# A change to a kernel

A Trainium2 kernel in raw Bass for eight cores. Each change is traced through the code before it is run; then its result is given, and at the end why.

## The inputs

From the reference program:

~~~python
kernel_name = 'mk_sandwich_d1_jaxref_1024_01be95'
def setup_inputs(seed: int = 0):
    np.random.seed(seed)
    _w = jnp.asarray
    def _L0_attn_setup():
        import jax, jax.numpy as jnp
        import numpy as np
        key = jax.random.key(seed)
        k1, k2, k3 = jax.random.split(key, 3)
        N, S, D = (8, 2048, 1024)
        x = jax.random.normal(k1, (N, S, D), dtype=jnp.float32)
        std = np.sqrt(2.0 / D).astype(np.float32)
        w_lhs = jax.random.normal(k2, (1, 1, D), dtype=jnp.float32) * std
        w_rhs = jax.random.normal(k3, (1, 1, D), dtype=jnp.float32) * std
        return {'x': x, 'w_lhs': w_lhs, 'w_rhs': w_rhs}
    _L0_attn_in = _L0_attn_setup()
    def _L0_ffn_setup():
        import jax, jax.numpy as jnp
        import numpy as np
        N_EXPERTS = 8
        TOP_K = 2
        D_MODEL = 1024
        HIDDEN = 4096
        ROUTED_H = 1024
        BATCH, SEQ = (2, 4096)
        key = jax.random.key(seed)
        ks = jax.random.split(key, 8)
        std = 0.02
        return {'x': jax.random.normal(ks[0], (BATCH, SEQ, D_MODEL), dtype=jnp.float32), 'w12': std * jax.random.normal(ks[1], (N_EXPERTS, 2 * ROUTED_H, D_MODEL), dtype=jnp.float32), 'w3': std * jax.random.normal(ks[2], (N_EXPERTS, D_MODEL, ROUTED_H), dtype=jnp.float32), 'shared_w1': std * jax.random.normal(ks[3], (HIDDEN, D_MODEL), dtype=jnp.float32), 'shared_w2': std * jax.random.normal(ks[4], (HIDDEN, D_MODEL), dtype=jnp.float32), 'shared_w3': std * jax.random.normal(ks[5], (D_MODEL, HIDDEN), dtype=jnp.float32), 'router_w': std * jax.random.normal(ks[6], (N_EXPERTS, D_MODEL), dtype=jnp.float32), 'expert_bias': jnp.zeros((N_EXPERTS,), dtype=jnp.float32)}
    _L0_ffn_in = _L0_ffn_setup()
    _d = {
        "L0_attn_x": _L0_attn_in["x"],
        "L0_attn_w_lhs": _L0_attn_in["w_lhs"],
        "L0_attn_w_rhs": _L0_attn_in["w_rhs"],
        "L0_ffn_w12": _L0_ffn_in["w12"],
        "L0_ffn_w3": _L0_ffn_in["w3"],
        "L0_ffn_shared_w1": _L0_ffn_in["shared_w1"],
        "L0_ffn_shared_w2": _L0_ffn_in["shared_w2"],
        "L0_ffn_shared_w3": _L0_ffn_in["shared_w3"],
        "L0_ffn_router_w": _L0_ffn_in["router_w"],
        "L0_ffn_expert_bias": _L0_ffn_in["expert_bias"],
    }
    _x0 = _d["L0_attn_x"]
    _d["L0_attn_x"] = jax.random.normal(jax.random.fold_in(jax.random.key(seed), 1), (8, 2048, 1024), dtype=_x0.dtype)
    del _x0
    return _d
~~~

## The kernel

This version passes the check below. Parts that the changes do not touch are left out, as marked.

~~~python
import numpy as np
import concourse.bass as bass
import concourse.mybir as mybir
from concourse.bass_utils import run_bass_kernel_spmd
F32 = mybir.dt.float32
BF16 = mybir.dt.bfloat16
I32 = mybir.dt.int32
U32 = mybir.dt.uint32
AX = mybir.AxisListType.X
ALU = mybir.AluOpType
ACT = mybir.ActivationFunctionType
P = 128
D = 1024
NCD = D // P
H_SH = 4096
NEXP = 8
RH = 1024
EPS = 1e-5
KB = 1024
NT = 16
T = NT * P
S_PIECES = [3, 3, 3, 3, 3, 3, 3, 3, 3, 3, 2]
UNITS = [[(0, 0), (1, 1)]] + [[(u + 1, (u + 1) % 2)] for u in range(1, 8)] + [[(9, 1), (10, 0)]]
NSU = len(UNITS)
assert sum(S_PIECES) * P == H_SH
DG = D + 2 * NEXP
NB = 16
XS_BLOCKS = NEXP * NB + 2
YS_BLOCKS = 40
NR = 4
NCST = 2 * NR * NEXP + NB + NEXP
def _act_table_idx(nc, set_name):
    from concourse.hw_specs import get_activation_tables
    for idx, name in enumerate(get_activation_tables(nc.m.arch).keys()):
        if name == set_name:
            return idx
    raise KeyError(set_name)
def build_program():
    QB = 512
    NQB = T // QB
    QT_PER_B = QB // P
    nc = bass.Bass("TRN2", target_bir_lowering=False, dynamic_dma_scratch_size=8 * KB)
    x_d = nc.dram_tensor("x", [T, D], F32, kind="ExternalInput").ap()
    wl_d = nc.dram_tensor("wl", [P, NCD], F32, kind="ExternalInput").ap()
    wr_d = nc.dram_tensor("wr", [P, NCD], F32, kind="ExternalInput").ap()
    ws_d = [nc.dram_tensor(f"ws{u}", [P, n * 3 * KB], F32, kind="ExternalInput").ap()
            for u, n in enumerate(S_PIECES)]
    we_d = nc.dram_tensor("we", [2 * NEXP, P, 12 * KB], F32, kind="ExternalInput").ap()
    rwt_d = nc.dram_tensor("rwt", [P, NCD * NEXP], F32, kind="ExternalInput").ap()
    cst_d = nc.dram_tensor("cst", [P, 3 * P + NCST], F32, kind="ExternalInput").ap()
    x2s_d = nc.dram_tensor("x2s", [T, D], F32, kind="Internal").ap()
    xs_d = nc.dram_tensor("xs", [XS_BLOCKS * P, DG // 2], I32, kind="Internal").ap()
    ys_d = nc.dram_tensor("ys", [YS_BLOCKS * P, D], F32, kind="Internal").ap()
    out_d = nc.dram_tensor("out", [T, D], F32, kind="ExternalOutput").ap()
    ARENA_B = 215 * KB
    _arena = nc.alloc_sbuf_tensor("arena0", [P, ARENA_B], mybir.dt.uint8)
    SB_BASE = nc.lookup_mloc(_arena).addr
    def sb_at(name, shape, dtype, off):
        fb = int(np.prod(shape[1:])) * mybir.dt.size(dtype)
        assert 0 <= off and off + fb <= ARENA_B, (name, off)
        return nc.alloc_sbuf_tensor_at(name, shape, dtype, offset=SB_BASE + off)
    a_fm = sb_at("afm", [P, NCD, T], BF16, 0)
    n1_fm = sb_at("n1fm", [P, NCD, T], BF16, 32 * KB)
    n1_tm = [sb_at(f"n1tm{i}", [P, D], BF16, (68 + 2 * i) * KB) for i in range(NT)]
    P_T = [sb_at(f"pt{b}", [P, NT, QB], BF16, (100 + 16 * b) * KB) for b in range(NQB)]
    x_off = [164, 168, 172, 192, 148, 152, 156, 160]
    x_r = [sb_at(f"xr{b}", [P, D], F32, o * KB) for b, o in enumerate(x_off)]
    sq = [sb_at(f"sq{b}", [P, NCD, P], BF16, (176 + 2 * b) * KB) for b in range(2)]
    lnb = [sb_at(f"lnb{b}", [1, 512], F32, o * KB) for b, o in enumerate((180, 182))]
    negb_row = sb_at("negb", [1, T], BF16, 184 * KB)
    zrow = sb_at("zrow", [P, DG // 2], I32, 188 * KB)
    n2_t = sb_at("n2fm", [P, NCD, T], BF16, 0)
    n2_fm = [n2_t[:, c, :] for c in range(NCD)]
    x2t = [sb_at(f"x2t{b}", [P, D], F32, (176 + 4 * b) * KB) for b in range(2)]
    n2_off = [184 * KB, 184 * KB + 2 * DG, 206 * KB] + [100 * KB + 2 * DG * b for b in range(7)]
    n2_buf = [0, 1, 2, 3, 4, 5, 6, 7, 8, 9, 0, 1, 3, 4, 5, 6]
    n2tm = [sb_at(f"n2tm{b}", [P, DG], BF16, o) for b, o in enumerate(n2_off)]
    s_off = [32 * KB, 50 * KB]
    e_off = [68 * KB, 92 * KB]
    s_all = [[sb_at(f"sall_{b}_{n}", [P, n * 3, KB], BF16, s_off[b]) for n in (2, 3)] for b in range(2)]
    s_w12 = [[s_all[b][n - 2][:, 0:2 * n, :].rearrange("p (n k) (c q) -> p n k c q", k=2, q=P)
              for n in (2, 3)] for b in range(2)]
    s_w3 = [[s_all[b][n - 2][:, 2 * n:3 * n, :] for n in (2, 3)] for b in range(2)]
    e_all = [sb_at(f"eall_{h}", [P, 12, KB], BF16, e_off[h]) for h in range(2)]
    e_w12 = [e_all[h][:, 0:8, :].rearrange("p (k c2) (c1 q) -> p k (c2 c1) q", k=2, q=512) for h in range(2)]
    e_w3 = [e_all[h][:, 8:12, :] for h in range(2)]
    acc = [sb_at(f"acc{i}", [P, D], F32, (116 + 4 * i) * KB) for i in range(NT)]
    ffn_off = [180 * KB]
    def sb_ffn(name, shape, dtype):
        o = ffn_off[0]
        ffn_off[0] += (int(np.prod(shape[1:])) * mybir.dt.size(dtype) + 63) // 64 * 64
        return sb_at(name, shape, dtype, o)
    xT = sb_ffn("xT", [P, NCD, P], BF16)
    xst = sb_ffn("xst", [P, DG], BF16)
    G = sb_ffn("G", [P, D], BF16)
    GT = sb_ffn("GT", [P, NCD, P], BF16)
    sg = [sb_ffn(f"sg{b}", [P, 512], F32) for b in range(2)]
    ysb = sb_ffn("ysb", [P, D], F32)
    SG_off = ffn_off[0]
    SG = [[sb_ffn(f"SG{b}_{j}", [P, 512], BF16) for j in range(6)] for b in range(2)]
    SG_end = ffn_off[0]
    rprod, rhot = (sb_at(n, [P, P], F32, (193 * KB + i * 512)) for i, n in enumerate(("rprod", "rhot")))
    NX2 = 4
    x2r = [sb_at(f"x2r{b}", [P, D], F32, (92 + 4 * b) * KB) for b in range(NX2)]
    osb = [sb_at(f"osb{b}", [P, D], F32, (108 + 4 * b) * KB) for b in range(2)]
    pp = SG_off
    def sb_seq(name, shape, dtype):
        nonlocal pp
        t = sb_at(name, shape, dtype, pp)
        fb = int(np.prod(shape[1:])) * mybir.dt.size(dtype)
        pp += (fb + 63) // 64 * 64
        return t
    wlv = sb_seq("wlv", [P, NCD], F32)
    wrv = sb_seq("wrv", [P, NCD], F32)
    wprod = sb_seq("wprod", [P, NCD], F32)
    tinyv = sb_seq("tinyv", [P, 1], F32)
    zf = sb_seq("zf", [P, P], F32)
    mv1 = sb_seq("mv1", [P, 2 * NT], F32)
    ve1, r1, nm1 = (sb_seq(n, [P, NT], F32) for n in ("ve1", "r1", "nm1"))
    assert pp <= 206 * KB and 206 * KB + 2 * DG <= SG_end
    pp = SG_end
    mhalf = sb_seq("mhalf", [P, 1], F32)
    onesb = sb_seq("onesb", [P, P], BF16)
    idnb = sb_seq("idnb", [P, P], BF16)
    ltri = sb_seq("ltri", [P, P], BF16)
    rwt_sb = sb_seq("rwt", [P, NCD, NEXP], BF16)
    RC = NR * NEXP
    csts = sb_seq("csts", [P, NCST], F32)
    biasr, iotaE, thr, base0 = (csts[:, 0:RC], csts[:, RC:2 * RC], csts[:, 2 * RC:2 * RC + NB],
                                csts[:, 2 * RC + NB:NCST])
    sc, vsc, mx8, ixf, E1, E2, tmp, prod = (
        sb_seq(n, [P, RC], F32) for n in ("sc", "vsc", "mx8", "ixf", "E1", "E2", "tmp", "prod"))
    ix8 = sb_seq("ix8", [P, RC], U32)
    M = sb_seq("M", [P, RC], BF16)
    base, cnt8, nb8, inc8, st8, one8, delta = (
        sb_seq(n, [P, NEXP], F32) for n in ("base", "cnt8", "nb8", "inc8", "st8", "one8", "delta"))
    slot = [sb_seq(f"slot{k}", [P, NT], F32) for k in range(2)]
    eF = [sb_seq(f"eF{k}", [P, NT], F32) for k in range(2)]
    idy = [sb_seq(f"idy{k}", [P, NT], U32) for k in range(2)]
    idx = [sb_seq(f"idx{k}", [P, NT], U32) for k in range(2)]
    gate = sb_seq("gate", [P, NEXP], F32)
    gs_i = sb_seq("gs_i", [P, NEXP], I32)
    ge_i = sb_seq("ge_i", [P, NEXP], I32)
    gap_i = sb_seq("gap_i", [P, NEXP], I32)
    shift = sb_seq("shift", [P, NT], F32)
    mvy, mv2 = (sb_seq(n, [P, 2 * NT], F32) for n in ("mvy", "mv2"))
    vey, ry, d2y, ve2, r2, nm2, den = (
        sb_seq(n, [P, NT], F32) for n in ("vey", "ry", "d2y", "ve2", "r2", "nm2", "den"))
    bns = [sb_seq(f"bns{b}", [P, 12], F32) for b in range(2)]
    mv, vpe, rstd, nmr, bnst = mv2, ve2, r2, nm2, bns
    assert pp <= ARENA_B, f"persist overflow {pp}"
    class Ps:
        def __init__(self):
            self.gs = []
        def alloc(self, name, shape, dtype=F32):
            g = nc.psum_tensor(name, shape, dtype)
            h = g.__enter__()
            self.gs.append(g)
            return h
        def close(self):
            for g in reversed(self.gs):
                g.__exit__(None, None, None)
            self.gs = []
# ... lines 164 to 186 left out
    def mksem(name):
        g = nc.semaphore(name)
        h = g.__enter__()
        sem_guards.append(g)
        return h
    names = ("s_c s_w s_cg s_z x20 x21 "
             "pe act dve pool ws0 ws1 we0 we1 "
             "yg0 yg1 yg2 yg3 yk0 yk1 yk2 yk3 xr0 xr1 xr2 xr3 os0 os1 "
             "cr_ha cr_hb cr_h1a cr_h2a cr_h1b cr_h2b cr_sa cr_sb cr_tp cr_gt cr_o cr_of "
             "cr_xp cr_xT cr_xl cr_xf cr_y cr_ys").split()
    names += [f"xl{i}" for i in range(8)]
    names += [f"sct{i}" for i in range(len(n2tm))]
    S = {n: mksem(n) for n in names}
    cnt = {n: 0 for n in names}
    _sem_name = {id(S[n]): n for n in names}
    def inc(s, n=1):
        cnt[_sem_name[id(s)]] += n
        return cnt[_sem_name[id(s)]]
    def cur(s):
        return cnt[_sem_name[id(s)]]
    ops = {"sync": [], "gpsimd": [], "tensor": [], "scalar": [], "vector": []}
    def E(eng, fn, drain=False):
        ops[eng].append((fn, drain))
    def W(eng, s, v):
        E(eng, lambda e, s=s, v=v: e.wait_ge(s, v))
    def dma(eng, out_ap, in_ap, s):
        v = inc(s, 16)
        E(eng, lambda e, o=out_ap, i=in_ap, ss=s: e.dma_start(out=o, in_=i).then_inc(ss, 16))
        return v
    x_tiled = x_d.rearrange("(n p) d -> n p d", p=P)
    x2s_tiled = x2s_d.rearrange("(n p) d -> n p d", p=P)
    xs_z = xs_d.rearrange("(n p) d -> p n d", p=P)
    ys_z = ys_d.rearrange("(n p) (a d) -> p n a d", p=P, d=P)
    out_tiled = out_d.rearrange("(n p) d -> n p d", p=P)
    TBL_LNEXP = _act_table_idx(nc, "natural_log_exp_and_others")
    TBL_SIG = _act_table_idx(nc, "sigmoid_and_others")
    TBL_SILU = _act_table_idx(nc, "silu_and_others")
    def load_table(idx):
        E("scalar", lambda e, idx=idx: e.add_instruction(
            mybir.InstLoadActFuncSet(name=nc.get_next_instruction_name(),
                                     act_func_set_id=idx, ins=[], outs=[])))
    load_table(TBL_LNEXP)
    waited = {}
    def wt(eng, tok):
        if tok is None:
            return
        if tok[0] == "dec":
            E(eng, lambda e: e.wait_ge(S[tok[1]], tok[2]).then_inc(S[tok[1]], -tok[2]))
        elif tok[0] == "peek":
            W(eng, S[tok[1]], tok[2])
        elif waited.get((eng, tok[0]), 0) < tok[1]:
            waited[(eng, tok[0])] = tok[1]
            W(eng, S[tok[0]], tok[1])
    def put(eng, fn, sem, drain=False):
        v = inc(S[sem])
        E(eng, lambda e: fn(e).then_inc(S[sem], 1), drain)
        return (sem, v)
    def give(eng, fn, sem):
        E(eng, lambda e: fn(e).then_inc(S[sem], 1))
    def credit(eng, sem, n=1):
        E(eng, lambda e: e.sem_inc(S[sem], n))
    def mm(out, lhsT, rhs, start, stop):
        return lambda e: e.matmul(out, lhsT, rhs, start=start, stop=stop, skip_group_check=True)
    def load(eng, out, in_, sem):
        return (sem, dma(eng, out, in_, S[sem]))
    def load_s_piece(p):
        n, sl = S_PIECES[p], slot_of[p]
        dma("gpsimd", s_all[sl][n - 2][:, 0:2 * n, :],
            ws_d[p][:, 0:n * 2 * KB].rearrange("p (a b) -> p a b", b=KB), S[f"ws{sl}"])
        dma("gpsimd", s_all[sl][n - 2][:, 2 * n:3 * n, :],
            ws_d[p][:, n * 2 * KB:n * 3 * KB].rearrange("p (a b) -> p a b", b=KB), S[f"ws{sl}"])
        s_loaded[p] = (f"ws{sl}", cur(S[f"ws{sl}"]))
    def load_e_half(k, h):
        for q in range(3):
            dma("gpsimd", e_all[h][:, 4 * q:4 * q + 4, :],
                we_d[2 * k + h, :, 4 * q * KB:(4 * q + 4) * KB].rearrange("p (a b) -> p a b", b=KB),
                S[f"we{h}"])
        e_loaded[(k, h)] = (f"we{h}", cur(S[f"we{h}"]))
    s_loaded, e_loaded = {}, {}
    slot_of = {p: sl for unit in UNITS for p, sl in unit}
    tiles_of = [[(p, sl, j) for p, sl in unit for j in range(S_PIECES[p])] for unit in UNITS]
    def V(fn, drain=True):
        E("vector", fn, drain)
    NXB = len(x_r)
    x_free, x_tok = {}, {}
    def x_load(n, buf):
        wt("sync", x_free.get(buf))
        x_tok[n] = load("sync", x_r[buf][:], x_tiled[n % NT], f"xl{buf}")
    load_table(TBL_LNEXP)
# ... lines 276 to 282 left out
        c_tok = load("sync", t_[:], o_, "s_c")
    for t_, o_ in ((idnb[:], cst_d[:, P:2 * P]), (onesb[:], cst_d[:, 0:P]), (ltri[:], cst_d[:, 2 * P:3 * P]),
                   (rwt_sb[:].rearrange("p c e -> p (c e)"), rwt_d[:, :])):
        cg_tok = load("gpsimd", t_, o_, "s_cg")
    E("vector", lambda e: e.memset(mhalf[:], -0.5))
    E("vector", lambda e: e.memset(tinyv[:], 1e-30))
    E("vector", lambda e: e.memset(zrow[:], 0))
    z_tok = put("vector", lambda e: e.memset(zf[:], 0.0), "dve")
    wt("gpsimd", z_tok)
    wt("scalar", z_tok)
    wt("tensor", cg_tok)
    def moments(src, i, mv_):
        b = i % 2
        V(lambda e: e.bn_stats(bns[b][:, 0:6], src[:, 0:512]), False)
        V(lambda e: e.bn_stats(bns[b][:, 6:12], src[:, 512:1024]))
        V(lambda e: e.bn_aggr(mv_[:, 2 * i:2 * i + 2], bns[b][:]))
    def rsqrt(i, r_, ve_, tok):
        wt("gpsimd", tok)
        return put("gpsimd", lambda e: e.tensor_tensor(r_[:, i:i + 1], ve_[:, i:i + 1], mhalf[:], ALU.pow), "pool")
    r1_tok, n1_tok, tp_tok, n1f_tok, af_tok, sq_tok, brow_tok = {}, {}, {}, {}, {}, {}, {}
    negb_tok, brow_free, lnb_free = {}, {}, {}
# ... lines 304 to 307 left out
    def tile(i):
        return slice(i * P, (i + 1) * P)
    def ln1_stats(i):
        wt("vector", x_tok[i])
        moments(x_r[i % NXB], i, mv1)
        t = put("vector", lambda e: e.tensor_scalar(
            ve1[:, i:i + 1], mv1[:, 2 * i + 1:2 * i + 2], float(EPS), None, ALU.add), "dve")
        r1_tok[i] = rsqrt(i, r1, ve1, t)
    def ln1_apply(i):
        wt("vector", r1_tok[i])
        t = put("vector", lambda e: e.tensor_scalar(
            nm1[:, i:i + 1], mv1[:, 2 * i:2 * i + 1], r1[:, i:i + 1], -1.0, ALU.mult, ALU.mult), "dve")
        wt("scalar", x_tok[i])
        wt("scalar", t)
# ... lines 322 to 325 left out
    def ln1_T(i):
        wt("tensor", n1_tok[i])
        wt("tensor", n1f_tok.get(i - 2))
        for c in range(NCD):
            f = lambda e, c=c: e.transpose(tp[i % 2][:, c, :], n1_tm[i][:, c * P:(c + 1) * P], idnb[:])
            if c == NCD - 1:
                tp_tok[i] = put("tensor", f, "pe")
            else:
                E("tensor", f)
    def ln1_fm(i):
        wt("scalar", tp_tok[i])
        n1f_tok[i] = put("scalar", lambda e: e.activation(n1_fm[:, :, tile(i)], tp[i % 2][:], ACT.Copy), "act")
# ... lines 338 to 370 left out
    def scores(b, it):
        k = ng[0] % 4
        ng[0] += 1
        q = slice(b * QB, (b + 1) * QB)
        wt("tensor", n1f_tok[QT_PER_B * b + QT_PER_B - 1])
        wt("tensor", af_tok[it])
        wt("tensor", stp_free.get(k))
        for c in range(NCD):
            E("tensor", mm(stp[k][:], a_fm[:, c, tile(it)], n1_fm[:, c, q], c == 0, False))
        wt("tensor", negb_tok[b])
        mm_s[0] = put("tensor", mm(stp[k][:], onesb[0:1, :], negb_row[:, q], False, True), "pe")
        to_exp.append((b, it, k, mm_s[0]))
    to_exp = []
    def exps():
        while to_exp:
            exp1(*to_exp.pop(0))
    def exp1(b, it, k, tok):
        wt("scalar", tok)
        exp_tok[b] = stp_free[k] = put("scalar", lambda e: e.activation(P_T[b][:, it, :], stp[k][:], ACT.Exp), "act")
    ready = []
    for s in range(NT + 3):
# ... lines 392 to 407 left out
        for _ in range(2):
            if ready:
                scores(*ready.pop(0))
        if s == NT - 1:
            wt("sync", z_tok)
            for z in range(XS_BLOCKS // 13):
                dma("sync", xs_z[:, z * 13:(z + 1) * 13, :],
                    zrow[:].rearrange("p (o d) -> p o d", o=1).to_broadcast([P, 13, DG // 2]), S["s_z"])
            for z in range(32, YS_BLOCKS):
                dma("sync", ys_z[:, z], zf[:].rearrange("p (a d) -> p a d", a=1).to_broadcast([P, NCD, P]), S["s_z"])
    exps()
    for g in ready:
        scores(*g)
        exps()
    z_done = ("s_z", cur(S["s_z"]))
    av_tok, den_tok, y_free, ry_tok, r2_tok, x2_tok, n2a_tok, tp2_tok, n2_tok, logit_tok = (
        {}, {}, {}, {}, {}, {}, {}, {}, {}, {})
    def av(g):
        b, s = g // QT_PER_B, g % QT_PER_B
        o = g % 2
        wt("tensor", exp_tok[b if g == 0 else NQB - 1])
        wt("tensor", y_free.get(g - 2))
        wt("tensor", brow_free[NQB - 1])
        for it in range(NT):
# ... lines 432 to 436 left out
            if it == NT - 1:
                av_tok[g] = put("tensor", f, "pe")
            else:
                E("tensor", f)
    def y1(g):
        o = g % 2
        s = slice(g, g + 1)
        wt("vector", av_tok[g])
        V(lambda e: e.tensor_copy(den[:, s], denp[o][:]), False)
        moments(avp[o], g, mvy)
        V(lambda e: e.scalar_tensor_tensor(d2y[:, s], den[:, s], float(EPS), den[:, s], ALU.mult, ALU.mult))
        t = put("vector", lambda e: e.tensor_add(vey[:, s], d2y[:, s], mvy[:, 2 * g + 1:2 * g + 2]), "dve")
        ry_tok[g] = rsqrt(g, ry, vey, t)
# ... lines 450 to 502 left out
    RPOS = 128
    def e3(t, n=NEXP):
        return t[:].rearrange("p (i e) -> p i e", e=n)
    def over(t, n):
        return t[:].rearrange("p (o e) -> p o e", o=1).to_broadcast([P, n, NEXP])
# ... lines 508 to 557 left out
    def scatter(i):
        b = n2_buf[i]
        wt("gpsimd", idx_tok[i // NR])
        wt("gpsimd", n2a_tok[i])
        wt("gpsimd", z_done)
        for k in range(2):
            v = inc(S[f"sct{b}"], 16)
            E("gpsimd", lambda e, k=k: e.indirect_dma_start(
                out=xs_d[:, :], out_offset=bass.IndirectOffsetOnAxis(ap=idx[k][:, i:i + 1], axis=0),
                in_=n2tm[b][:].bitcast(I32), in_offset=None).then_inc(S[f"sct{b}"], 16))
        sct[i] = buf_free[b] = (f"sct{b}", v)
    for g in range(4):
# ... lines 570 to 597 left out
    def n2_turn(g):
        if g == NT - 2:
            n2a(NT - 1)
        n2t(g)
        if g == NT - 1:
            for i in range(NT - NR, NT):
                logits(i)
    wt("gpsimd", av_tok[NT - 1])
    load_e_half(0, 0)
    BT, BX = 2, 3
    pair_free = [y_free[NT - 2], y_free[NT - 1]]
    bank_free = [None] * 4
# ... lines 610 to 614 left out
    state = {}
    e_done = {}
    rel = []
    hooks = []
    post = {"u": None}
    def p1(u, tb, j, mid=None):
        pr = grp[0] % 2
        grp[0] += 1
# ... lines 623 to 631 left out
        for k in range(2):
            for c in range(NCD):
                f = mm(hp[pr][k][:], w[:, jl, k, c, :], n2_fm[c][:, q], c == 0, c == NCD - 1)
                if c == NCD - 1:
                    toks.append(put("tensor", f, "pe"))
                else:
                    E("tensor", f)
            if k == 0:
# ... lines 640 to 642 left out
                wt("scalar", toks[0])
                ta = put("scalar", lambda e: e.activation(sg[pr][:], hp[pr][0][:], ACT.Silu), "act")
                for r in rel_act:
                    r(ta)
# ... lines 647 to 651 left out
        wt("vector", SG_free[b])
        tv = put("vector", lambda e: e.tensor_mul(SG[b][j][:], sg[pr][:], hp[pr][1][:]), "dve")
        pair_free[pr] = tv
        last_p1[0] = toks[1]
        if hooks:
            hooks.pop(0)()
        return tv
    rel_act = []
    last_add = [None]
    last_p1 = [None]
    def p2(u, tb, b, ready):
        tiles = tiles_of[u]
        wt("tensor", ready)
        for tt in range(4):
            ti = tb * 4 + tt
            for h in range(2):
                k = banks[bank_i[0] % len(banks)]
                bank_i[0] += 1
                wt("tensor", bank_free[k])
                for j, (piece, sl, jl) in enumerate(tiles):
                    w = s_w3[sl][S_PIECES[piece] - 2]
                    f = mm(ob[k][:], SG[b][j][:, tt * P:(tt + 1) * P], w[:, jl, h * 512:(h + 1) * 512],
                           j == 0, j == len(tiles) - 1)
                    if j == len(tiles) - 1:
                        t = put("tensor", f, "pe")
                    else:
                        E("tensor", f)
                wt("vector", t)
                a = acc[ti][:, h * 512:(h + 1) * 512]
                if u == 0 and ti == NT - 1:
                    wt("vector", x2_tok[NT - 2])
                if u == NSU - 1:
                    wt("vector", yk_tok[ti])
                if u == 0:
                    bank_free[k] = put("vector", lambda e, a=a, k=k: e.tensor_copy(a, ob[k][:]), "dve")
                else:
                    bank_free[k] = put("vector", lambda e, a=a, k=k: e.tensor_add(a, a, ob[k][:]), "dve")
                last_add[0] = bank_free[k]
            if u == NSU - 1:
                final_stats(ti)
        SG_free[b] = t
        return t
    regs = {}
    for eng, et in (("tensor", nc.tensor), ("scalar", nc.scalar), ("vector", nc.vector), ("sync", nc.sync)):
        regs[eng] = [nc.alloc_register(et.engine, f"{n}_{eng}") for n in ("blo", "bhi")]
    def load_regs(eng, lo_ap, hi_ap):
        wt(eng, state["tab"])
        lo, hi = regs[eng]
        E(eng, lambda e: e.reg_load(lo, lo_ap))
        E(eng, lambda e: e.reg_load(hi, hi_ap))
    def loop(eng, body):
# ... lines 703 to 708 left out
        def f(e):
            with e.If_lt(lo, hi):
                with e.Fori(lo, hi) as i:
                    i.min_val, i.max_val = 0, 38
                    reg["i"] = i
                    for fn, dr in inner:
                        fn(e)
                        if dr:
                            e.drain()
        E(eng, f)
    def e_h(half, which):
        for c in range(NCD):
            f = mm(hp[half][which][:], xT[:, c, :], e_w12[half][:, which, c, :], c == 0, c == NCD - 1)
            if c == NCD - 1:
                give("tensor", f, f"cr_h{which + 1}{'ab'[half]}")
            else:
                E("tensor", f)
    def e_T():
        wt("tensor", ("dec", "cr_hb", 1))
        for j in range(NCD):
            f = lambda e, j=j: e.transpose(tps[:, j, :], G[:, j * P:(j + 1) * P], idnb[:])
            if j == NCD - 1:
                give("tensor", f, "cr_tp")
            else:
                E("tensor", f)
    def e_X():
        wt("tensor", ("dec", "cr_xl", 16))
        for c in range(NCD):
            f = lambda e, c=c: e.transpose(xps[:, c, :], xst[:, c * P:(c + 1) * P], idnb[:])
            if c == NCD - 1:
                give("tensor", f, "cr_xp")
            else:
                E("tensor", f)
# ... lines 742 to 752 left out
    def act_h(half):
        wt("scalar", ("dec", f"cr_h1{'ab'[half]}", 1))
        give("scalar", lambda e: e.activation(sg[half][:], hp[half][0][:], ACT.Silu), f"cr_s{'ab'[half]}")
    def act_out():
        wt("scalar", ("dec", "cr_o", 1))
        wt("scalar", ("dec", "cr_ys", 16))
        give("scalar", lambda e: e.activation(ysb[:, 0:512], ob[0][:], ACT.Copy), "cr_y")
        wt("scalar", ("dec", "cr_o", 1))
        give("scalar", lambda e: e.activation(ysb[:, 512:1024], ob[1][:], ACT.Copy), "cr_y")
    def dve_h(half, k):
        ab = "ab"[half]
        wt("vector", ("dec", f"cr_s{ab}", 1))
        wt("vector", ("dec", f"cr_h2{ab}", 1))
        give("vector", lambda e: e.scalar_tensor_tensor(
            G[:, half * 512:(half + 1) * 512], sg[half][:], gate[:, k:k + 1], hp[half][1][:], ALU.mult, ALU.mult),
             f"cr_h{ab}")
    def dve_T():
        wt("vector", ("dec", "cr_tp", 1))
        give("vector", lambda e: e.tensor_copy(GT[:], tps[:]), "cr_gt")
    def dve_X():
        wt("vector", ("dec", "cr_xp", 1))
        V(lambda e: e.drain(), False)
        V(lambda e: e.tensor_copy(gate[:], xst[:, D:DG].bitcast(F32)))
        credit("vector", "cr_xf")
        give("vector", lambda e: e.tensor_copy(xT[:], xps[:]), "cr_xT")
    def expert(k, pending):
        for eng in ("tensor", "scalar", "vector"):
            load_regs(eng, gs_i[0:1, k:k + 1], ge_i[0:1, k:k + 1])
            E(eng, lambda e, eng=eng: e.reg_add(regs[eng][0], regs[eng][0], 1))
        wt("tensor", e_loaded[(k, 0)])
        wt("tensor", ("dec", "cr_xT", 1))
        wt("tensor", pair_free[0])
        e_h(0, 0)
        e_h(0, 1)
        act_h(0)
        dve_h(0, k)
        if pending is not None:
            pending()
        wt("tensor", e_loaded[(k, 1)])
        wt("tensor", pair_free[1])
        e_h(1, 0)
        e_h(1, 1)
        act_h(1)
        dve_h(1, k)
        wt("tensor", bank_free[BX])
        e_X()
        dve_X()
        for b in (BT, 0, 1):
            wt("tensor", bank_free[b])
        credit("tensor", "cr_of")
        def pe_turn(i):
            wt("tensor", ("dec", "cr_xT", 1))
            wt("tensor", ("dec", "cr_ha", 1))
            e_h(0, 0)
            e_T()
            e_h(0, 1)
            e_h(1, 0)
            e_h(1, 1)
            e_X()
            e_S2()
        def act_turn(i):
            act_h(0)
            act_h(1)
            act_out()
        def dve_turn(i):
            dve_T()
            dve_h(0, k)
            dve_h(1, k)
            dve_X()
        loop("tensor", pe_turn)
        loop("scalar", act_turn)
        loop("vector", dve_turn)
        pair_free[0], pair_free[1] = ("dec", "cr_ha", 1), None
        bank_free[0], bank_free[1] = ("dec", "cr_of", 1), None
        bank_free[BT], bank_free[BX] = None, ("peek", "cr_xT", 1)
        grp[0] = 0
        bank_i[0] = 0
    def expert_mid():
        e_T()
        dve_T()
    def expert_end(k):
        e_S2()
        act_out()
        rel.append(lambda t: e_done.__setitem__(k, t))
        rel_act.append(lambda t: e_done.__setitem__((k, "act"), t))
    def r_last():
        load_table(TBL_SIG)
        route_a(NT // NR - 1)
        load_table(TBL_SILU)
        credit("scalar", "cr_ys", 16)
    def r_blocks():
        bank_free[BT] = pos_free[NT // NR - 1]
        bank_free[BX] = n2_tok[NT - 1]
        V(lambda e: e.drain(), False)
        V(lambda e: e.tensor_sub(cnt8[:], base[:], base0))
        V(lambda e: e.tensor_tensor(
            rprod[:].rearrange("p (e k) -> p e k", k=NB),
            cnt8[:].rearrange("p (e o) -> p e o", o=1).to_broadcast([P, NEXP, NB]),
            thr.rearrange("p (o k) -> p o k", o=1).to_broadcast([P, NEXP, NB]), ALU.is_gt))
        V(lambda e: e.reduce_sum(nb8[:], rprod[:].rearrange("p (e k) -> p e k", k=NB), axis=AX))
        V(lambda e: e.tensor_scalar(nb8[:], nb8[:], 1.0, None, ALU.max), False)
        V(lambda e: e.memset(one8[:], 1.0))
        V(lambda e: e.tensor_tensor_scan(inc8[:], one8[:], nb8[:], 0.0, ALU.mult, ALU.add), False)
        V(lambda e: e.tensor_scalar(gap_i[:], nb8[:], -1.0, float(NB), ALU.mult, ALU.add))
        V(lambda e: e.tensor_sub(st8[:], inc8[:], nb8[:]), False)
        V(lambda e: e.tensor_copy(ge_i[:], inc8[:]))
        state["tab"] = put("vector", lambda e: e.tensor_copy(gs_i[:], st8[:]), "dve", drain=True)
    def r_out():
        V(lambda e: e.scalar_tensor_tensor(delta[:], st8[:], float(P), base0, ALU.mult, ALU.subtract))
        for k in range(2):
            V(lambda e, k=k: e.tensor_tensor(
                e3(rhot), iotaE[:, 0:NEXP].rearrange("p (o e) -> p o e", o=1).to_broadcast([P, NT, NEXP]),
                eF[k][:].rearrange("p (i o) -> p i o", o=1).to_broadcast([P, NT, NEXP]), ALU.is_equal))
            V(lambda e: e.tensor_tensor(e3(rprod), e3(rhot), over(delta, NT), ALU.mult))
            V(lambda e: e.reduce_sum(vpe[:], e3(rprod), axis=AX))
            state["idy"] = put("vector", lambda e, k=k: e.tensor_add(idy[k][:], vpe[:], slot[k][:]), "dve", drain=True)
    def blocks_begin():
        for b in buf_free:
            wt("sync", buf_free[b])
        load_regs("sync", gs_i[0:1, 0:1], ge_i[0:1, NEXP - 1:NEXP])
        ends = [nc.alloc_register(nc.sync.engine, f"end{k}") for k in range(NEXP - 1)]
        gaps = [nc.alloc_register(nc.sync.engine, f"gap{k}") for k in range(NEXP - 1)]
        row, past = (nc.alloc_register(nc.sync.engine, n) for n in ("row", "past"))
        for k in range(NEXP - 1):
            E("sync", lambda e, k=k: e.reg_load(ends[k], ge_i[0:1, k:k + 1]))
            E("sync", lambda e, k=k: e.reg_load(gaps[k], gap_i[0:1, k:k + 1]))
        def place(e):
            e.reg_mov(row, ahead)
            for k in range(NEXP - 1):
                e.reg_alu(past, ahead, ends[k], op=ALU.is_ge)
                e.reg_alu(past, past, gaps[k], op=ALU.mult)
                e.reg_add(row, row, past)
        def rows(e):
            r = e.snap(row, min_val=0, max_val=XS_BLOCKS - 1)
            e.dma_start(out=xst[:].bitcast(I32), in_=xs_d[bass.ts(r, P), :]).then_inc(S["cr_xl"], 16)
        ahead = nc.alloc_register(nc.sync.engine, "ahead")
        E("sync", lambda e: e.dma_start(out=xst[:].bitcast(I32), in_=xs_d[0:P, :]).then_inc(S["cr_xl"], 16))
        E("sync", lambda e: e.reg_mov(ahead, 1))
        E("sync", place)
        wt("sync", ("dec", "cr_xf", 1))
        E("sync", rows)
        def sp_turn(i):
            E("sync", lambda e: e.reg_add(ahead, ahead, 1))
            E("sync", place)
            wt("sync", ("dec", "cr_xf", 1))
            E("sync", rows)
            wt("sync", ("dec", "cr_y", 2))
            credit("sync", "cr_of")
            E("sync", lambda e: e.dma_start(out=ys_d[bass.ts(i(), P), :], in_=ysb[:]).then_inc(S["cr_ys"], 16))
        loop("sync", sp_turn)
    def then(*fs):
        def f():
            for g, a in fs:
                g(*a)
        return f
    def e0_load():
        for b in buf_free:
            wt("gpsimd", buf_free[b])
        load_e_half(0, 1)
    hooks += [then((n2_turn, (NT - 2,)), (route_b, (2,)), (scatter, (8,))),
              then((n2_turn, (NT - 1,)), (scatter, (9,))),
              then((r_last, ()), (scatter, (10,))),
              then((ranks, (3,)), (scatter, (11,))),
              then((route_b, (3,)), (r_blocks, ()), (scatter, (12,))),
              then((r_out, ()), (scatter, (13,))),
              then((scatter, (14,)), (scatter, (15,)), (blocks_begin, ()), (e0_load, ()))]
    yk_tok = {}
    def gathers():
        wt("gpsimd", e_done[(NEXP - 1, "act")])
        wt("gpsimd", ("peek", "cr_ys", 16))
        wt("gpsimd", e_done[NEXP - 1])
        wt("gpsimd", last_add[0])
        first = {}
        def gather(i, k):
            s = f"{'yg' if k == 0 else 'yk'}{i % 4}"
            v = inc(S[s], 16)
            E("gpsimd", lambda e: e.indirect_dma_start(
                out=acc[i][:], out_offset=None, in_=ys_d[:, :],
                in_offset=bass.IndirectOffsetOnAxis(ap=idy[k][:, i:i + 1], axis=0),
                compute_op=ALU.add).then_inc(S[s], 16))
            return (s, v)
        for i in range(NT + 2):
            if i < NT:
                first[i] = gather(i, 0)
            if i >= 2:
                wt("gpsimd", first[i - 2])
                wt("gpsimd", yk_tok.get(i - 6))
                yk_tok[i - 2] = gather(i - 2, 1)
    def final_stats(i):
        b = i % 2
        a = acc[i]
        V(lambda e: e.drain(), False)
        V(lambda e: e.bn_stats(bnst[b][:, 0:6], a[:, 0:512]), False)
        V(lambda e: e.bn_stats(bnst[b][:, 6:12], a[:, 512:1024]))
        V(lambda e: e.bn_aggr(mv[:, 2 * i:2 * i + 2], bnst[b][:]))
        t = put("vector", lambda e: e.tensor_scalar(
            vpe[:, i:i + 1], mv[:, 2 * i + 1:2 * i + 2], float(EPS), None, ALU.add), "dve")
        wt("gpsimd", t)
        state[("rstd", i)] = put("gpsimd", lambda e: e.tensor_tensor(
            rstd[:, i:i + 1], vpe[:, i:i + 1], mhalf[:], ALU.pow), "pool")
        if i > 0:
            final_out(i - 1)
        if i == NT - 1:
            final_out(i)
    def x2_load(i):
        if i < NX2:
            wt("sync", e_done[NEXP - 1])
        wt("sync", state.get(("add", i - NX2)))
        state[("x2", i)] = load("sync", x2r[i % NX2][:], x2s_tiled[i, :, :], f"xr{i % NX2}")
    def final_out(i):
        b = i % 2
        wt("vector", state[("rstd", i)])
        V(lambda e: e.tensor_scalar(nmr[:, i:i + 1], mv[:, 2 * i:2 * i + 1], -1.0, None, ALU.mult))
        t = put("vector", lambda e: e.scalar_tensor_tensor(
            nmr[:, i:i + 1], nmr[:, i:i + 1], rstd[:, i:i + 1], shift[:, i:i + 1], ALU.mult, ALU.add), "dve")
        wt("scalar", t)
        wt("scalar", state.get(("out", i - 2)))
        t = put("scalar", lambda e: e.activation(osb[b][:], acc[i][:], ACT.Identity,
                                                 bias=nmr[:, i:i + 1], scale=rstd[:, i:i + 1]), "act")
        wt("gpsimd", t)
        wt("gpsimd", state[("x2", i)])
        state[("add", i)] = put("gpsimd", lambda e: e.tensor_tensor(
            osb[b][:], osb[b][:], x2r[i % NX2][:], ALU.add), "pool")
        wt("sync", state[("add", i)])
        state[("out", i)] = load("sync", out_tiled[i, :, :], osb[b][:], f"os{b}")
        if i + NX2 < NT:
            x2_load(i + NX2)
    pending = None
    for u in range(NSU):
        nt = len(tiles_of[u])
        for tb in range(4):
            b = nblk[0] % 2
            for j in range(nt):
                k = u - 1 if j == 0 and tb == 0 and u >= 1 else None
                before_e0 = u == 0 and tb == 3 and j == nt - 1
                if before_e0:
                    wt("tensor", bank_free[BX])
                    e_X()
                tok = p1(u, tb, j, None if k is None else expert_mid)
                if before_e0:
                    dve_X()
                if k is not None:
                    expert_end(k)
                    if k + 1 < NEXP:
                        state["next_e"] = k + 1
                elif state.get("next_e") is not None:
                    k = state.pop("next_e")
                    wt("gpsimd", e_done[k - 1])
                    load_e_half(k, 0)
                    load_e_half(k, 1)
                    load_s_piece(UNITS[u + 1][0][0])
                if j == min(1, tb) and pending is not None:
                    pending()
                    pending = None
                if u == NEXP and tb == 0 and j == 1:
                    gathers()
                    for i in range(NX2):
                        x2_load(i)
            def pend(u=u, tb=tb, b=b, tok=tok):
                t = p2(u, tb, b, tok)
                if tb == 3 and u == 0:
                    wt("gpsimd", t)
                    load_s_piece(UNITS[1][0][0])
                if tb == 3 and u == NSU - 2:
                    wt("gpsimd", t)
                    load_s_piece(UNITS[-1][1][0])
            pending = pend
            nblk[0] += 1
        if u == 0:
            banks[:] = [0, 1, 2, 3]
        if u < NEXP:
            expert(u, pending)
            pending = None
    pending()
    for i in (NT - 2, NT - 1):
        wt("sync", state[("out", i)])
    with nc.Block() as block:
        def emit(eng, name):
            for f, dr in ops[name]:
                f(eng)
                if dr:
                    eng.drain()
        @block.sync
        def _(eng):
            emit(eng, "sync")
        @block.gpsimd
        def _(eng):
            emit(eng, "gpsimd")
        @block.tensor
        def _(eng):
            emit(eng, "tensor")
        @block.scalar
        def _(eng):
            emit(eng, "scalar")
        @block.vector
        def _(eng):
            emit(eng, "vector")
    for g in reversed(sem_guards):
        g.__exit__(None, None, None)
    return nc
def _tiles(w12, w3, n):
    a = w12.reshape(2, n, P, NCD, P).transpose(4, 1, 0, 3, 2).reshape(P, n * 2 * D)
    b = w3.T.reshape(n, P, D).transpose(1, 0, 2).reshape(P, n * D)
    return np.ascontiguousarray(np.concatenate([a, b], axis=1))
def _prep_inputs(L0_attn_x, L0_attn_w_lhs, L0_attn_w_rhs, L0_ffn_w12, L0_ffn_w3,
# ... lines 1058 to 1080 left out
    bias = np.tile(f(L0_ffn_expert_bias).reshape(1, NEXP), (P, NR))
    ones = np.ones((P, P), np.float32)
    iota = np.tile(np.arange(NEXP, dtype=np.float32), (P, NR))
    thr = np.tile(np.arange(NB, dtype=np.float32) * P, (P, 1))
    base = np.tile(np.arange(NEXP, dtype=np.float32) * (NB * P), (P, 1))
# ... lines 1086 to 1092 left out
def kernel(L0_attn_x, L0_attn_w_lhs, L0_attn_w_rhs, L0_ffn_w12, L0_ffn_w3,
           L0_ffn_shared_w1, L0_ffn_shared_w2, L0_ffn_shared_w3,
           L0_ffn_router_w, L0_ffn_expert_bias):
    in_maps = _prep_inputs(L0_attn_x, L0_attn_w_lhs, L0_attn_w_rhs, L0_ffn_w12,
                           L0_ffn_w3, L0_ffn_shared_w1, L0_ffn_shared_w2,
                           L0_ffn_shared_w3, L0_ffn_router_w, L0_ffn_expert_bias)
    nc = build_program()
    res = run_bass_kernel_spmd(nc, in_maps, core_ids=list(range(len(in_maps))))
    return np.stack([np.asarray(r["out"], dtype=np.float32) for r in res.results])
~~~

## The check

Each version is built for the chip and then run in the instruction-level simulator with its race detector on. The run must end, and the outputs must be finite and agree with the reference within bounds. A version can fail by a data race, a semaphore race, a deadlock, NaN or inf, wrong values, a read of memory that it has not written, or a refusal by the build. The simulator fills memory that was never written with NaN and refuses most reads of bytes that still belong to an earlier tile.

## Change 1, to the kernel above

~~~diff
--- before.py
+++ after.py
@@ -20,7 +20,8 @@
 NT = 16
 T = NT * P
 S_PIECES = [3, 3, 3, 3, 3, 3, 3, 3, 3, 3, 2]
-UNITS = [[(0, 0), (1, 1)]] + [[(u + 1, (u + 1) % 2)] for u in range(1, 8)] + [[(9, 1), (10, 0)]]
+UNITS = [[(u, u % 2)] for u in range(9)] + [[(9, 1), (10, 0)]]
+NPRE = 2
 NSU = len(UNITS)
 assert sum(S_PIECES) * P == H_SH
 DG = D + 2 * NEXP
@@ -72,7 +73,7 @@
     n2_t = sb_at("n2fm", [P, NCD, T], BF16, 0)
     n2_fm = [n2_t[:, c, :] for c in range(NCD)]
     x2t = [sb_at(f"x2t{b}", [P, D], F32, (176 + 4 * b) * KB) for b in range(2)]
-    n2_off = [184 * KB, 184 * KB + 2 * DG, 206 * KB] + [100 * KB + 2 * DG * b for b in range(7)]
+    n2_off = [184 * KB, 184 * KB + 2 * DG, 204 * KB] + [100 * KB + 2 * DG * b for b in range(7)]
     n2_buf = [0, 1, 2, 3, 4, 5, 6, 7, 8, 9, 0, 1, 3, 4, 5, 6]
     n2tm = [sb_at(f"n2tm{b}", [P, DG], BF16, o) for b, o in enumerate(n2_off)]
     s_off = [32 * KB, 50 * KB]
@@ -97,12 +98,12 @@
     sg = [sb_ffn(f"sg{b}", [P, 512], F32) for b in range(2)]
     ysb = sb_ffn("ysb", [P, D], F32)
     SG_off = ffn_off[0]
-    SG = [[sb_ffn(f"SG{b}_{j}", [P, 512], BF16) for j in range(6)] for b in range(2)]
+    SG = [[sb_ffn(f"SG{b}_{j}", [P, 512], BF16) for j in range(5)] for b in range(2)]
     SG_end = ffn_off[0]
     rprod, rhot = (sb_at(n, [P, P], F32, (193 * KB + i * 512)) for i, n in enumerate(("rprod", "rhot")))
-    NX2 = 4
-    x2r = [sb_at(f"x2r{b}", [P, D], F32, (92 + 4 * b) * KB) for b in range(NX2)]
-    osb = [sb_at(f"osb{b}", [P, D], F32, (108 + 4 * b) * KB) for b in range(2)]
+    NX2 = 8
+    x2r = [sb_at(f"x2r{b}", [P, D], F32, (68 + 4 * b) * KB) for b in range(NX2)]
+    osb = [sb_at(f"osb{b}", [P, D], F32, (100 + 4 * b) * KB) for b in range(4)]
     pp = SG_off
     def sb_seq(name, shape, dtype):
         nonlocal pp
@@ -114,10 +115,9 @@
     wrv = sb_seq("wrv", [P, NCD], F32)
     wprod = sb_seq("wprod", [P, NCD], F32)
     tinyv = sb_seq("tinyv", [P, 1], F32)
-    zf = sb_seq("zf", [P, P], F32)
     mv1 = sb_seq("mv1", [P, 2 * NT], F32)
     ve1, r1, nm1 = (sb_seq(n, [P, NT], F32) for n in ("ve1", "r1", "nm1"))
-    assert pp <= 206 * KB and 206 * KB + 2 * DG <= SG_end
+    assert pp <= 204 * KB and 204 * KB + 2 * DG <= SG_end
     pp = SG_end
     mhalf = sb_seq("mhalf", [P, 1], F32)
     onesb = sb_seq("onesb", [P, P], BF16)
@@ -136,9 +136,11 @@
         sb_seq(n, [P, NEXP], F32) for n in ("base", "cnt8", "nb8", "inc8", "st8", "one8", "delta"))
     slot = [sb_seq(f"slot{k}", [P, NT], F32) for k in range(2)]
     eF = [sb_seq(f"eF{k}", [P, NT], F32) for k in range(2)]
+    ysl = [sb_seq(f"ysl{k}", [P, NT], F32) for k in range(2)]
     idy = [sb_seq(f"idy{k}", [P, NT], U32) for k in range(2)]
     idx = [sb_seq(f"idx{k}", [P, NT], U32) for k in range(2)]
     gate = sb_seq("gate", [P, NEXP], F32)
+    one1 = sb_seq("one1", [P, 1], F32)
     gs_i = sb_seq("gs_i", [P, NEXP], I32)
     ge_i = sb_seq("ge_i", [P, NEXP], I32)
     gap_i = sb_seq("gap_i", [P, NEXP], I32)
@@ -191,7 +193,7 @@
         return h
     names = ("s_c s_w s_cg s_z x20 x21 "
              "pe act dve pool ws0 ws1 we0 we1 "
-             "yg0 yg1 yg2 yg3 yk0 yk1 yk2 yk3 xr0 xr1 xr2 xr3 os0 os1 "
+             "ya0 ya1 ya2 ya3 yk0 yk1 yk2 yk3 xr0 xr1 xr2 xr3 xr4 xr5 xr6 xr7 os0 os1 os2 os3 "
              "cr_ha cr_hb cr_h1a cr_h2a cr_h1b cr_h2b cr_sa cr_sb cr_tp cr_gt cr_o cr_of "
              "cr_xp cr_xT cr_xl cr_xf cr_y cr_ys").split()
     names += [f"xl{i}" for i in range(8)]
@@ -216,7 +218,7 @@
     x_tiled = x_d.rearrange("(n p) d -> n p d", p=P)
     x2s_tiled = x2s_d.rearrange("(n p) d -> n p d", p=P)
     xs_z = xs_d.rearrange("(n p) d -> p n d", p=P)
-    ys_z = ys_d.rearrange("(n p) (a d) -> p n a d", p=P, d=P)
+    ys_z = ys_d.rearrange("(n p) (a d) -> p n a d", p=P, d=512)
     out_tiled = out_d.rearrange("(n p) d -> n p d", p=P)
     TBL_LNEXP = _act_table_idx(nc, "natural_log_exp_and_others")
     TBL_SIG = _act_table_idx(nc, "sigmoid_and_others")
@@ -286,8 +288,8 @@
         cg_tok = load("gpsimd", t_, o_, "s_cg")
     E("vector", lambda e: e.memset(mhalf[:], -0.5))
     E("vector", lambda e: e.memset(tinyv[:], 1e-30))
-    E("vector", lambda e: e.memset(zrow[:], 0))
-    z_tok = put("vector", lambda e: e.memset(zf[:], 0.0), "dve")
+    E("vector", lambda e: e.memset(one1[:], 1.0))
+    z_tok = put("vector", lambda e: e.memset(zrow[:], 0), "dve")
     wt("gpsimd", z_tok)
     wt("scalar", z_tok)
     wt("tensor", cg_tok)
@@ -413,8 +415,9 @@
             for z in range(XS_BLOCKS // 13):
                 dma("sync", xs_z[:, z * 13:(z + 1) * 13, :],
                     zrow[:].rearrange("p (o d) -> p o d", o=1).to_broadcast([P, 13, DG // 2]), S["s_z"])
-            for z in range(32, YS_BLOCKS):
-                dma("sync", ys_z[:, z], zf[:].rearrange("p (a d) -> p a d", a=1).to_broadcast([P, NCD, P]), S["s_z"])
+            for z in range(24, YS_BLOCKS):
+                dma("sync", ys_z[:, z], zrow[:, 0:512].bitcast(F32).rearrange("p (a d) -> p a d", a=1).to_broadcast([P, 2, 512]),
+                    S["s_z"])
     exps()
     for g in ready:
         scores(*g)
@@ -657,7 +660,7 @@
             hooks.pop(0)()
         return tv
     rel_act = []
-    last_add = [None]
+    add_tok = {}
     last_p1 = [None]
     def p2(u, tb, b, ready):
         tiles = tiles_of[u]
@@ -686,8 +689,10 @@
                     bank_free[k] = put("vector", lambda e, a=a, k=k: e.tensor_copy(a, ob[k][:]), "dve")
                 else:
                     bank_free[k] = put("vector", lambda e, a=a, k=k: e.tensor_add(a, a, ob[k][:]), "dve")
-                last_add[0] = bank_free[k]
-            if u == NSU - 1:
+                add_tok[(u, ti)] = bank_free[k]
+            if u == NSU - 1 and tb < 3:
+                hooks.append(lambda ti=ti: final_stats(ti))
+            elif u == NSU - 1:
                 final_stats(ti)
         SG_free[b] = t
         return t
@@ -865,7 +870,10 @@
                 eF[k][:].rearrange("p (i o) -> p i o", o=1).to_broadcast([P, NT, NEXP]), ALU.is_equal))
             V(lambda e: e.tensor_tensor(e3(rprod), e3(rhot), over(delta, NT), ALU.mult))
             V(lambda e: e.reduce_sum(vpe[:], e3(rprod), axis=AX))
-            state["idy"] = put("vector", lambda e, k=k: e.tensor_add(idy[k][:], vpe[:], slot[k][:]), "dve", drain=True)
+            V(lambda e, k=k: e.tensor_add(ysl[k][:], vpe[:], slot[k][:]))
+        for k, op in enumerate((ALU.min, ALU.max)):
+            state["idy"] = put("vector", lambda e, k=k, op=op: e.tensor_tensor(
+                idy[k][:], ysl[0][:], ysl[1][:], op), "dve")
     def blocks_begin():
         for b in buf_free:
             wt("sync", buf_free[b])
@@ -909,6 +917,9 @@
         for b in buf_free:
             wt("gpsimd", buf_free[b])
         load_e_half(0, 1)
+    def next_s_load():
+        wt("gpsimd", state["slot"])
+        load_s_piece(UNITS[NPRE][0][0])
     hooks += [then((n2_turn, (NT - 2,)), (route_b, (2,)), (scatter, (8,))),
               then((n2_turn, (NT - 1,)), (scatter, (9,))),
               then((r_last, ()), (scatter, (10,))),
@@ -916,28 +927,31 @@
               then((route_b, (3,)), (r_blocks, ()), (scatter, (12,))),
               then((r_out, ()), (scatter, (13,))),
               then((scatter, (14,)), (scatter, (15,)), (blocks_begin, ()), (e0_load, ()))]
-    yk_tok = {}
-    def gathers():
-        wt("gpsimd", e_done[(NEXP - 1, "act")])
-        wt("gpsimd", ("peek", "cr_ys", 16))
-        wt("gpsimd", e_done[NEXP - 1])
-        wt("gpsimd", last_add[0])
-        first = {}
-        def gather(i, k):
-            s = f"{'yg' if k == 0 else 'yk'}{i % 4}"
-            v = inc(S[s], 16)
-            E("gpsimd", lambda e: e.indirect_dma_start(
-                out=acc[i][:], out_offset=None, in_=ys_d[:, :],
-                in_offset=bass.IndirectOffsetOnAxis(ap=idy[k][:, i:i + 1], axis=0),
-                compute_op=ALU.add).then_inc(S[s], 16))
-            return (s, v)
-        for i in range(NT + 2):
-            if i < NT:
-                first[i] = gather(i, 0)
-            if i >= 2:
-                wt("gpsimd", first[i - 2])
-                wt("gpsimd", yk_tok.get(i - 6))
-                yk_tok[i - 2] = gather(i - 2, 1)
+    hooks += [then() for _ in range(6)] + [next_s_load]
+    ya_tok, yk_tok = {}, {}
+    def gather(i, k):
+        s = f"{'ya' if k == 0 else 'yk'}{i % 4}"
+        v = inc(S[s], 16)
+        E("gpsimd", lambda e: e.indirect_dma_start(
+            out=acc[i][:], out_offset=None, in_=ys_d[:, :],
+            in_offset=bass.IndirectOffsetOnAxis(ap=idy[k][:, i:i + 1], axis=0),
+            compute_op=ALU.add).then_inc(S[s], 16))
+        return (s, v)
+    def gather_lower(i):
+        if i == 0:
+            wt("gpsimd", state["idy"])
+            wt("gpsimd", state["ys"])
+        wt("gpsimd", add_tok[(NSU - 2, i)])
+        wt("gpsimd", ya_tok.get(i - 4))
+        ya_tok[i] = gather(i, 0)
+    def gather_upper(i):
+        if i == 0:
+            wt("gpsimd", e_done[(NEXP - 1, "act")])
+            wt("gpsimd", ("peek", "cr_ys", 16))
+            wt("gpsimd", e_done[NEXP - 1])
+        wt("gpsimd", ya_tok[i])
+        wt("gpsimd", yk_tok.get(i - 4))
+        yk_tok[i] = gather(i, 1)
     def final_stats(i):
         b = i % 2
         a = acc[i]
@@ -957,16 +971,17 @@
     def x2_load(i):
         if i < NX2:
             wt("sync", e_done[NEXP - 1])
+            wt("sync", yk_tok[i])
         wt("sync", state.get(("add", i - NX2)))
         state[("x2", i)] = load("sync", x2r[i % NX2][:], x2s_tiled[i, :, :], f"xr{i % NX2}")
     def final_out(i):
-        b = i % 2
+        b = i % 4
         wt("vector", state[("rstd", i)])
         V(lambda e: e.tensor_scalar(nmr[:, i:i + 1], mv[:, 2 * i:2 * i + 1], -1.0, None, ALU.mult))
         t = put("vector", lambda e: e.scalar_tensor_tensor(
             nmr[:, i:i + 1], nmr[:, i:i + 1], rstd[:, i:i + 1], shift[:, i:i + 1], ALU.mult, ALU.add), "dve")
         wt("scalar", t)
-        wt("scalar", state.get(("out", i - 2)))
+        wt("scalar", state.get(("out", i - 4)))
         t = put("scalar", lambda e: e.activation(osb[b][:], acc[i][:], ACT.Identity,
                                                  bias=nmr[:, i:i + 1], scale=rstd[:, i:i + 1]), "act")
         wt("gpsimd", t)
@@ -983,8 +998,8 @@
         for tb in range(4):
             b = nblk[0] % 2
             for j in range(nt):
-                k = u - 1 if j == 0 and tb == 0 and u >= 1 else None
-                before_e0 = u == 0 and tb == 3 and j == nt - 1
+                k = u - NPRE if j == 0 and tb == 0 and u >= NPRE else None
+                before_e0 = u == NPRE - 1 and tb == 3 and j == nt - 1
                 if before_e0:
                     wt("tensor", bank_free[BX])
                     e_X()
@@ -1004,27 +1019,38 @@
                 if j == min(1, tb) and pending is not None:
                     pending()
                     pending = None
-                if u == NEXP and tb == 0 and j == 1:
-                    gathers()
+                    if u == NSU - 2 and tb == 1:
+                        wt("scalar", ("dec", "cr_ys", 16))
+                        credit("scalar", "cr_ys", 16)
+                        state["ys"] = put("scalar", lambda e: e.activation(one1[:], one1[:], ACT.Copy), "act")
+                    if u == NSU - 2 and tb > 0:
+                        for i in range(4 * tb - 4, 4 * tb):
+                            gather_lower(i)
+                if u == NSU - 1 and tb == 0 and j == 1:
+                    for i in range(NT):
+                        gather_upper(i)
                     for i in range(NX2):
                         x2_load(i)
             def pend(u=u, tb=tb, b=b, tok=tok):
                 t = p2(u, tb, b, tok)
-                if tb == 3 and u == 0:
-                    wt("gpsimd", t)
-                    load_s_piece(UNITS[1][0][0])
+                if tb == 3 and u < NPRE - 1:
+                    state["slot"] = t
                 if tb == 3 and u == NSU - 2:
+                    for i in range(12, 16):
+                        gather_lower(i)
                     wt("gpsimd", t)
                     load_s_piece(UNITS[-1][1][0])
             pending = pend
             nblk[0] += 1
-        if u == 0:
+        if u == NPRE - 1:
             banks[:] = [0, 1, 2, 3]
-        if u < NEXP:
-            expert(u, pending)
+        if u >= NPRE - 1 and u < NSU - 1:
+            expert(u - NPRE + 1, pending)
             pending = None
+    while hooks:
+        hooks.pop(0)()
     pending()
-    for i in (NT - 2, NT - 1):
+    for i in range(NT - 4, NT):
         wt("sync", state[("out", i)])
     with nc.Block() as block:
         def emit(eng, name):
~~~

### Trace

1. Hunks in diff order.
- `UNITS`: ten units, one piece each for u=0..8, then (9,1),(10,0). `NPRE = 2`.
- `n2_off[2]`: 206 to 204 KB. SG: six to five tiles per buffer.
- `x2r`: eight buffers at 68..100 KB. `osb`: four at 100..116 KB.
- `zf` removed. `ysl`, `one1` added. Semaphores `ya*`, `xr4-7`, `os2-3` added, `yg*` removed.
- ys zeroing: blocks 24..39 from `zrow`.
- `add_tok` replaces `last_add`. `final_stats` deferred through `hooks` for tb<3.
- `r_out`: idy becomes min and max of the two rows.
- `next_s_load` is hook 14.
- `gathers` splits into `gather_lower` and `gather_upper`.
- Main loop: experts start after unit 1. Leftover hooks are flushed. The end waits on four stores.

2. Space in bytes. FFN base 184320; xT 2048, xst 2112, G 2048, GT 2048, sg 4096, ysb 4096 give SG_off = 200768. Ten SG tiles give SG_end = 211008. n2tm[2] is 208896..210976, inside. The early vectors take 576 bytes and end at 201344, below 208896. The persistent area starts 2048 lower and gains 192, so it still fits. Tiles: 9*3+5 = 32, and no unit exceeds 5, so five SG tiles suffice.

3. Does SG[1] overwrite n2tm[2] before scatter(2) has read it? SG[1][2] is 207936..208960 and overlaps by 64 bytes; SG[1][3] and [4] overlap too. The first such write is p1 number 6 (u=0, tb=1, j=2). The printed line is `wt("vector", SG_free[b])`; the initial SG_free is in a left-out part, as are some p1 waits. The old layout overlapped SG[1][3..5] in the same way and so needed scatter(2) ordered before those writes too. Undecided by printed lines, with no printed fault.

4. zrow is 192512..194592 and overlaps n2tm[1] by 64 bytes and sg[0]. The new zero DMAs read it longer. All 10+16 DMAs raise `s_z` before `z_done` is taken as `cur(...)` = 416, so every wait on z_done covers them. The views are `[P,2,512]` on both sides, F32 over zero bits. n2a is left out.

5. Hooks. There are 7+6+1 = 14. Unit 0 has 12 p1 calls. p1 13 is u=1, tb=0, j=0; after it `j == min(1, tb)` runs p2(0,3), which sets `state["slot"]`. p1 14 pops `next_s_load`, which waits that pe token and loads piece 2 into slot 0, last read by p2(0,3). Key and bytes are ready.

6. Later pieces. u=2: k=0, next_e=1, so j=1 waits e_done[0] and loads piece 3 into slot 1; p2(1,3) ran inside expert(0), before e_done[0]. u=8 loads piece 9 into slot 1. pend(8,3) waits t and loads piece 10 into slot 0, last used by piece 8. The initial load of pieces 0 and 1 is left out; both versions need both.

7. First expert block. `before_e0` is u=1, tb=3, j=2, which is p1 24, the same count as before. blocks_begin ran at hook 7. Units 0 and 1 keep the initial `banks` (left out), so BX is to stay free for xps. expert(0) decrements `cr_xT` before its pending p2 may use bank 3. p2(0,0) now comes after p1 5 instead of 8, still after hook 5's `bank_free[BT]`/`[BX]` assignments. Experts run for u=1..8, k=0..7, and ends run for u=2..9.

8. r_out. ysl is written with a drain, then min and max write idy. The token of the second covers the first, since VectorE is strict FIFO. gather_lower(0) waits `state["idy"]`. tensor_tensor from F32 to U32 is the form of the old add. Expert regions ascend in ys, so min is the lower expert, at most 6.

9. Are lower rows stored when gathered? At u=8, tb=1, expert_end(6) has been issued. The store of its last block L needs cr_xf for block L+1, given inside expert(6), and cr_y 2. Scalar then does `("dec", "cr_ys", 16)`, which is met only when that store lands: the Trainium skill's DMA page says the full 16 means all data landed. Earlier stores were awaited by earlier act_out calls. The credit restores 16 from the same engine, so expert 7's first act_out still passes and knows the store finished. The ACT copy of one1 (memset before z_tok) raises `act`; gpsimd waits it. The semaphore keeps one holder at a time.

10. Does gather_lower race with expert 7's ys stores? Its operand is `in_=ys_d[:, :]`, but its rows belong to experts 0..6, while those stores write expert 7's blocks, so the addresses are disjoint. A checker that took the whole tensor as read would see a race. The passing scatters, two unordered indirect DMAs into `xs_d[:, :]`, suggest row-wise accounting at least for writes. The zeroing from block 24 covers a whole-tensor initialization check if experts 0..6 fill 24 blocks, that is if expert 7 holds at most 1024 of 4096 pairs. The zero writes precede the stores through z_done, scatter and blocks_begin.

11. acc ordering. gather_lower(i) waits `add_tok[(8, i)]`, the second half's add. Calls at tb=1,2,3 cover 0..11 after p2(8,tb-1); pend(8,3) covers 12..15. gather_upper(i) waits ya_tok[i], so no two accumulates overlap. p2(9) waits yk_tok[ti]. Waits on i-4 keep one DMA per semaphore. gather_upper(0) retains e_done[(7,"act")], the cr_ys peek and e_done[7].

12. Final hooks. p2(9,0) at tb=1, j=1 appends 4, popped at j=2,3,4 and tb=2, j=0. p2(9,1) likewise. p2(9,2) leaves one, final_stats(11), flushed before the last pending. Order stays ascending, so `state[("rstd", i-1)]` exists. Each starts with a drain after the adds. The ring of four osb is guarded by out i-4.

13. x2r at 68..100 KB covers e_all[0] and part of e_all[1]. x2_load waits e_done[7]; reuse waits add i-8. osb writes follow through the unit 9 chain. Sync is past its expert loop by then.

14. Cycle check: gpsimd at gather_lower(0) waits scalar, which waits the sync store of expert 6's last block. None of these waits for gpsimd work queued behind. Final rsqrt sits behind all upper gathers, whose waits come from earlier work. No cycle appears.

15. Weighing: no printed line gives a certain fault. The riskiest access is the early gather of ys_d beside expert 7's stores, closed by `ALU.min` with the `cr_ys` decrement and act token. Residual risks are whole-tensor race accounting and the left-out initial SG_free. The forecast is a pass.

Verdict before the run: it passes the check (chance of passing: 72 in 100).

### Result

The version passed the check. It also gave the right result on a Trainium2 chip.

## Why change 1 passed

A near version failed with a semaphore race:

~~~text
SemaphoreRace: Activation (I-8368) decrements semaphore 151:cr_ys from 16 to 0 and is not ordered after Pool (I-804)'s wait for it >= 16, which this update can make false again: on hardware the wait may pass before that, after it, or never.
~~~

From that version to this one (the hunks that bear on the fault; 3 others are left out):

~~~diff
--- before.py
+++ after.py
@@ -142,4 +141,5 @@
     idx = [sb_seq(f"idx{k}", [P, NT], U32) for k in range(2)]
     gate = sb_seq("gate", [P, NEXP], F32)
+    one1 = sb_seq("one1", [P, 1], F32)
     gs_i = sb_seq("gs_i", [P, NEXP], I32)
     ge_i = sb_seq("ge_i", [P, NEXP], I32)
@@ -289,6 +289,6 @@
     E("vector", lambda e: e.memset(mhalf[:], -0.5))
     E("vector", lambda e: e.memset(tinyv[:], 1e-30))
-    E("vector", lambda e: e.memset(zrow[:], 0))
-    z_tok = put("vector", lambda e: e.memset(zf[:], 0.0), "dve")
+    E("vector", lambda e: e.memset(one1[:], 1.0))
+    z_tok = put("vector", lambda e: e.memset(zrow[:], 0), "dve")
     wt("gpsimd", z_tok)
     wt("scalar", z_tok)
@@ -940,6 +941,5 @@
         if i == 0:
             wt("gpsimd", state["idy"])
-            wt("gpsimd", e_done[(NEXP - 2, "act")])
-            wt("gpsimd", ("peek", "cr_ys", 16))
+            wt("gpsimd", state["ys"])
         wt("gpsimd", add_tok[(NSU - 2, i)])
         wt("gpsimd", ya_tok.get(i - 4))
@@ -1020,4 +1020,8 @@
                     pending()
                     pending = None
+                    if u == NSU - 2 and tb == 1:
+                        wt("scalar", ("dec", "cr_ys", 16))
+                        credit("scalar", "cr_ys", 16)
+                        state["ys"] = put("scalar", lambda e: e.activation(one1[:], one1[:], ACT.Copy), "act")
                     if u == NSU - 2 and tb > 0:
                         for i in range(4 * tb - 4, 4 * tb):
~~~

The easiest place to break was the early lower gather. Pool must know that expert 6's last rows are stored, yet Activation also consumes `cr_ys`. Before each pair of output copies, `act_out` runs `wt("scalar", ("dec", "cr_ys", 16))`.

The near version had Pool do `wt("gpsimd", ("peek", "cr_ys", 16))` in `gather_lower(0)`. Nothing made expert 7's next decrement wait for that look. The message names this: Activation (I-8368) takes 151:cr_ys from 16 to 0, unordered after Pool (I-804)'s wait. That the decrement is expert 7's first `act_out` is likely. The rule comes from the message: a decrement that can make a wait false again must be ordered after it.

Here Activation consumes the 16 itself, returns it with `credit("scalar", "cr_ys", 16)`, then raises `act` through the copy on `one1`. Pool waits on `state["ys"]`, which comes from `act`, a semaphore counted upward by `put`. The DMA page makes the full 16 mean that the store has landed.

The peek kept in `gather_upper(0)` is safe. It follows `e_done[(NEXP - 1, "act")]`, and no later `cr_ys` decrement exists. That placement also protected the passing kernel's peek in `gathers`.

The trace in hindsight. The forecast was right. Step 9 decided it: it followed the Activation decrement, the credit and the `act` token. It said less plainly why Pool must not look at `cr_ys` itself.

One equation in step 10 is too strong: that expert 7 holds at most 1024 pairs is enough for experts 0..6 to fill 24 blocks, but it is not required, since `r_blocks` rounds each expert's count up to whole blocks.

Step 10 left open whether the detector would treat `in_=ys_d[:, :]` as the whole tensor; the simulator run reported no such race. Its suggestion from the scatters was a guess. Steps 3 and 7 rested on the left-out initial `SG_free`, p1 waits and `banks`, and step 4 on the left-out `n2a`. The run raised no fault there, without showing which unseen line orders them. The separate chip result was also right for this version. The near version on a chip: not run.

To carry over. When a new early reader looks at a semaphore that another engine decrements for reuse, check that the next decrement is ordered after that look, or that the decrementing engine passes the fact on through a semaphore that only grows.
